# A change to a kernel

A Trainium2 kernel in raw Bass. Each change is traced through the code before it is run; then its result is given, and at the end why.

## The inputs

The reference program's inputs, by name, type and shape:

~~~text
L0_attn_x: float32 [16, 512, 256]
L0_attn_norm_w: float32 [256]
L0_attn_norm_b: float32 [256]
L0_attn_in_proj_w: float32 [1288, 256]
L0_attn_conv_w: float32 [768, 4]
L0_attn_conv_b: float32 [768]
L0_attn_dt_bias: float32 [8]
L0_attn_A_log: float32 [8]
L0_attn_D: float32 [8]
L0_attn_rms_w: float32 [512]
L0_attn_out_proj_w: float32 [256, 512]
L0_ffn_tile_sigs: float32 [8, 256]
L0_ffn_W: float32 [8, 256, 256]
L0_ffn_b: float32 [8, 256]
~~~

## The kernel

This version passes the check below. Parts that the changes do not touch are left out, as marked.

~~~python
import concourse.bass as bass
from concourse import mybir
from contextlib import ExitStack
import numpy as np
P = 128
SEQS, SEQ, DM = 16, 512, 256
TOK = SEQS * SEQ
NCH = TOK // P
CPS = SEQ // P
KT = DM // P
H, HD, NST = 8, 64, 128
DI = H * HD
ZT = DI // P
XT = (DI + 2 * NST) // P
DPROJ = 2 * DI + 2 * NST + H
TAPS = 4
# ... lines 17 to 23 stand in the diff
def program(nc, x, norm_w, norm_b, in_proj_w, conv_w, conv_b, dt_bias, A_log, D, rms_w, out_proj_w,
            tile_sigs, ffn_W, ffn_b, out):
    fp32, fp16, bf16, i32 = mybir.dt.float32, mybir.dt.float16, mybir.dt.bfloat16, mybir.dt.int32
    ACT, ALU, AX = mybir.ActivationFunctionType, mybir.AluOpType, mybir.AxisListType
    xT_d = nc.dram_tensor("xT_scratch", (SEQS, P, 2 * KT * SEQ), fp16).ap()
    cs_d = nc.dram_tensor("cs_scratch", (PARTS * H, TOK), bf16).ap()
    sorted_d = nc.dram_tensor("sorted_scratch", (FT * P, DM), fp32).ap()
    gate_d = nc.dram_tensor("gate_scratch", (FT * P, DM), fp32).ap()
    x_g = x.rearrange("b (c p) d -> b p c d", p=P)
    out_g = out.rearrange("b (c p) d -> b p c d", p=P)
    ctx = ExitStack()
    with ctx:
        def sem(name):
            return ctx.enter_context(nc.semaphore(name))
        def sbuf(stack, name, shape, dt=fp32):
            return stack.enter_context(nc.sbuf_tensor(name, shape, dt))
        bankL = ctx.enter_context(nc.psum_tensor("bankL", [P, 2 * 512], fp32))
        bank = [ctx.enter_context(nc.psum_tensor(f"bank{i}", [P, 512], fp32)) for i in range(6)]
# ... lines 42 to 48 stand in the diff
        cw = sbuf(ctx, "cw", [P, XT, TAPS])
        cb = sbuf(ctx, "cb", [P, XT])
        D_bc = sbuf(ctx, "D_bc", [P, H])
        blk = sbuf(ctx, "blk", [PARTS * H, H, P], bf16)
        maskneg = sbuf(ctx, "maskneg", [P, P], bf16)
        norm_st = sbuf(ctx, "norm_st", [P, NCH, 2])
        dt_all = sbuf(ctx, "dt_all", [P, NCH, H])
        w_all = sbuf(ctx, "w_all", [P, NCH, H])
        ea_all = sbuf(ctx, "ea_all", [P, NCH, H])
        tot_all = sbuf(ctx, "tot_all", [P, NCH, H])
        pos_all = sbuf(ctx, "pos_all", [P, NCH], i32)
# ... lines 60 to 62 left out
        sd_all = sbuf(low_stack, "sd_all", [P, NCH, 2 * H])
        mhi = sbuf(low_stack, "mhi", [P, KT, 2 * H], fp16)
        mlo = sbuf(low_stack, "mlo", [P, KT, 2 * H], fp16)
# ... lines 66 to 73 left out
        ones_b = sbuf(low_stack, "ones_b", [P, P], bf16)
        stri_b = sbuf(low_stack, "stri_b", [P, P], bf16)
        zrow = sbuf(low_stack, "zrow", [P, DM * 4])
        xg = sbuf(low_stack, "xg", [P, 4, CPS, DM])
        w_stack = ExitStack()
# ... lines 79 to 84 stand in the diff
        nbrep = sbuf(w_stack, "nbrep", [P, KT, P])
        nw64 = sbuf(w_stack, "nw64", [P, KT])
        w_stack.close()
        p1_stack = ExitStack()
        x1g = sbuf(p1_stack, "x1g", [P, 2, CPS, DM])
        xTs = sbuf(p1_stack, "xTs", [P, 2, 2, KT, SEQ], fp16)
# ... lines 91 to 95 left out
        t = [sbuf(low_stack, f"t{i}", [P, NCH * H]) for i in range(5)]
        csp = sbuf(low_stack, "csp", [P, NCH, PARTS * H], bf16)
        csT = sbuf(low_stack, "csT", [PARTS * H, TOK], bf16)
        rt = [sbuf(low_stack, f"rt{i}", [P, NCH * H]) for i in range(3)]
        ohb = sbuf(low_stack, "ohb", [P, NCH * E], bf16)
        keep = sbuf(low_stack, "keep", [P, E, NCH])
        sm = sbuf(low_stack, "sm", [P, 6, NCH])
# ... lines 103 to 106 left out
        fstage = sbuf(low_stack, "fstage", [P, E, DM])
        fw = sbuf(high_stack, "ffn_w", [P, 2, KT, E, DM], fp16)
        fb = sbuf(high_stack, "ffn_b", [P, E, DM], fp16)
        te = sbuf(high_stack, "tile_expert", [P, FT // FG], i32)
        rows_stack = ExitStack()
        xn_all = sbuf(rows_stack, "xn_all", [P, NCH, DM])
        sx = sbuf(rows_stack, "sx", [P, 4, CPS, DM])
        idx = sbuf(rows_stack, "idx", [P, 4, CPS], i32)
        rows_stack.close()
        ft = sbuf(high_stack, "ffn_x", [P, FG, DM])
        fxT = sbuf(high_stack, "ffn_xT", [P, 4, 2, KT, P], fp16)
        gt = sbuf(high_stack, "ffn_gate", [P, 4, DM])
        high_stack.close()
        low_stack.close()
        xT = sbuf(ctx, "xT", [P, 2, 2, KT, SEQ], fp16)
        vraw = sbuf(ctx, "vraw", [P, XT, TAPS - 1 + SEQ])
        xc = sbuf(ctx, "xc", [P, 2, XT, SEQ])
        sz = sbuf(ctx, "sz", [P, 2, CPS, DI])
        y = sbuf(ctx, "y", [P, 2, DI])
# ... lines 126 to 132 stand in the diff
        ms = sbuf(ctx, "ms", [P, CPS])
        rstd = sbuf(ctx, "rstd", [P, CPS])
        gidx = sbuf(ctx, "gidx", [P, 2, CPS], i32)
        sbuf(ctx, "expert_weights_rest", [P, WEIGHTS_REST])
        fo = sbuf(ctx, "fo", [P, 2, DM])
        gin = sbuf(ctx, "gin", [P, 2, CPS, DM])
        ob = sbuf(ctx, "ob", [P, CPS, DM])
        sbuf(ctx, "expert_rows_rest", [P, ROWS_REST])
        xin = sbuf(ctx, "xin", [P, 2, CPS, DM])
        csl = sbuf(ctx, "csl", [32, 2, SEQ], bf16)
        csr = sbuf(ctx, "csr", [32, 2, H, CPS, P], bf16)
        Em = sbuf(ctx, "Em", [P, 2, H, P])
        xsT = sbuf(ctx, "xsT", [P, 2, DI])
        Xdt = sbuf(ctx, "Xdt", [P, 2, DI])
        Xw = sbuf(ctx, "Xw", [P, 2, DI])
        xD = sbuf(ctx, "xD", [P, 2, DI])
# ... lines 149 to 154 stand in the diff
        wlink, bias_mm, nb_ready = sem("setup_vector_step"), sem("bias_mm"), sem("nb_ready")
        setup_done, zero_written, z_ready = sem("setup_done"), sem("zero_written"), sem("zeros_ready")
        x_loaded = [sem(f"x_loaded{r}") for r in range(4)]
        aggr_go, scatter_go, gather_go = sem("aggr_go"), sem("scatter_go"), sem("gather_go")
        stats, aggr, var_ready, rs_ready, x1_ready, xn_ready = (
            sem(n) for n in ("stats_done", "aggr_done", "var_ready", "rs_ready", "x1_ready", "xn_ready"))
        T_done, hi_ready, lo_ready, sc_done, sd_ready = (sem(n) for n in ("T_done", "hi_ready", "lo_ready", "sc_done", "sd_ready"))
        xT_stored = [sem(f"xT_stored{r}") for r in range(2)]
        vstep, softexp_in, softexp_out, a_ready, cs_mm, cs_copied, exps_done = (sem(n) for n in (
            "vstep", "softexp_in", "softexp_out", "a_ready", "cs_mm", "cs_copied", "exps_done"))
        csp_ready, csT_done, csT_evac, cs_stored = (sem(n) for n in ("csp_ready", "csT_done", "csT_evac", "cs_stored"))
        oh_ready, rank_mm, pos_ready = (sem(n) for n in ("oh_ready", "rank_mm", "pos_ready"))
        sx_loaded = [sem(f"sx_loaded{r}") for r in range(4)]
        scattered = [sem(f"scattered{r}") for r in range(4)]
        ft_loaded = [sem(f"ft_loaded{r}") for r in range(FG)]
        fT_done, fhi, flo, fmm, fsilu = (sem(n) for n in ("fT_done", "ffn_hi", "ffn_lo", "ffn_mm", "ffn_silu"))
        g_stored = [sem(f"g_stored{r}") for r in range(4)]
        main_const = sem("main_const")
        xT_loaded = [sem(f"xT_loaded{b}") for b in range(2)]
        cs_loaded = [sem(f"cs_loaded{b}") for b in range(2)]
        xin_loaded = [sem(f"xin_loaded{b}") for b in range(2)]
        g_loaded = [sem(f"g_loaded{b}") for b in range(2)]
        inproj_done, inproj_evac, tap0, conv_step, xc_ready, sz_ready = (sem(n) for n in (
# ... lines 178 to 185 stand in the diff
            "Xw_ready", "xD_ready", "Sd_ready", "yD_ready", "gated", "sq_done", "ms_ready", "rstd_ready", "gidx_ready", "xn_done"))
        out_stored = sem("out_stored")
        NW = 11
        wcols = [(i * P, min(P, DPROJ - i * P)) for i in range(NW)]
        N_SMALL = 16 * 11
        f_in = lambda r: (bank[0], bank[1], bank[4], bank[5])[r % 4][:, 0:DM]
        f_out = lambda r: (bank[2][:, 0:DM], bank[3][:, 0:DM], bankL[:, 0:DM], bankL[:, 512:512 + DM])[r % 4]
        block = ctx.enter_context(nc.Block())
        @block.sync
        def _(sp):
# ... lines 196 to 199 left out
            with nc.allow_non_contiguous_dma(reason="small vectors by channel"):
                sp.dma_start(nwb[:, 0, :], norm_w.rearrange("(k p) -> p k", p=P)).then_inc(small_loaded, 16)
                sp.dma_start(nwb[:, 1, :], norm_b.rearrange("(k p) -> p k", p=P)).then_inc(small_loaded, 16)
                sp.dma_start(rmsw[:, :], rms_w.rearrange("(k p) -> p k", p=P)).then_inc(small_loaded, 16)
# ... lines 204 to 214 left out
            def first_pass(q, more):
                for r in range(4):
                    j = 4 * q + r
                    sp.wait_ge(xn_ready, j + 1)
                    if more:
# ... lines 220 to 246 left out
            for r in range(4):
                sp.wait_ge(scattered[r], 16 * SEQS)
# ... lines 249 to 267 left out
            def main_io(s, b, first, last):
                if not last:
                    if not first:
                        sp.wait_ge(fin_step, 12 * s)
# ... lines 272 to 275 left out
                if not first:
                    sp.wait_ge(fin_step, 12 * s)
# ... lines 278 to 285 left out
            sp.wait_ge(fin_step, 12 * SEQS)
            sp.dma_start(out_g[SEQS - 1], ob[:, :, :]).then_inc(out_stored, 16)
            sp.wait_ge(out_stored, 16 * SEQS)
        @block.gpsimd
        def _(pool):
# ... lines 291 to 329 left out
            pool.tensor_copy(ident_b[:, :], ident[:, :]).then_inc(const_ready, 1)
# ... lines 331 to 336 left out
            pool.wait_ge(sd_ready, SEQS)
# ... lines 338 to 350 left out
            for r in range(4):
                pool.wait_ge(scattered[r], 16 * SEQS)
            pool.memset(csl[:, :, :], 1.0).then_inc(main_const, 1)
            def x_products(s, c):
# ... lines 355 to 357 left out
                pool.wait_ge(xsT_evac, n + 1)
                if c < CPS - 1:
                    pool.tensor_tensor(Xw[:, c % 2, :].rearrange("p (h d) -> p h d", d=HD), xs3, hb(w_of(w_all, n)), ALU.mult).then_inc(Xw_ready, 1)
                pool.tensor_tensor(xD[:, c % 2, :].rearrange("p (h d) -> p h d", d=HD), xs3, hb(D_bc[:, :]), ALU.mult).then_inc(xD_ready, 1)
                if c in (1, 2):
                    pool.wait_ge(S_ready, 3 * s + c)
                    pool.tensor_tensor(Sd[:, :].rearrange("p (h d) -> p h d", d=HD), S[:, :].rearrange("p (h d) -> p h d", d=HD),
                                       hb(w_of(tot_all, n)), ALU.mult).then_inc(Sd_ready, 1)
            def root(n, c):
                pool.wait_ge(sq_done, n + 1)
                pool.tensor_tensor(ms[:, c:c + 1], ssq[:, c:c + 1], epsc[:, :], ALU.add).then_inc(ms_ready, 1)
                pool.wait_ge(ms_ready, n + 1)
                pool.tensor_tensor(rstd[:, c:c + 1], ms[:, c:c + 1], mhalf[:, 0:1], ALU.pow).then_inc(rstd_ready, 1)
            def gather(s, b, chunks, fin):
                if chunks[0] == 0:
                    if fin is not None:
                        pool.wait_ge(fin_step, fin)
                    pool.tensor_copy(gidx[:, b, :], pos_all[:, bass.ts(s, CPS)]).then_inc(gidx_ready, 1)
                    pool.wait_ge(gidx_ready, s + 1)
                    pool.sem_inc(gather_go, 1)
                for c in chunks:
                    pool.indirect_dma_start(out=gin[:, b, c, :], out_offset=None, in_=gate_d,
                                            in_offset=bass.IndirectOffsetOnAxis(ap=gidx[:, b, c:c + 1], axis=0)).then_inc(g_loaded[b], 16)
            def main(s, b, first, more):
                for c in range(CPS):
                    n = 4 * s + c
                    if not (first and c == 0):
                        root(n - 1, (c - 1) % CPS)
                    pool.wait_ge(y_raw, n + 1)
                    if c > 0:
                        pool.tensor_tensor(y[:, c % 2, :], y[:, c % 2, :], xD[:, c % 2, :], ALU.add).then_inc(yD_ready, 1)
# ... lines 389 to 392 left out
                    pool.tensor_tensor(y[:, c % 2, :], y[:, c % 2, :], sz[:, b, c, :], ALU.mult).then_inc(gated, 1)
                    if first and c == 0:
                        for r in range(4):
                            pool.wait_ge(g_stored[r], 16 * (FT // 4))
                        gather(0, 0, (0, 1, 2, 3), None)
                    if c < CPS - 1:
# ... lines 399 to 406 stand in the diff
                main(2 * p + 1, 1, False, True)
                main(2 * p + 2, 0, False, True)
            main(SEQS - 1, 1, False, False)
            root(NCH - 1, CPS - 1)
        @block.scalar
        def _(act):
            n = 0
            for k in range(KT):
                for m, (c0, cn) in enumerate(wcols):
                    act.wait_ge(wtr_done, n + 1)
                    act.activation(wT[:, k, c0:c0 + cn], (bank[0], bank[1], bank[5])[n % 3][:, 0:cn], ACT.Copy).then_inc(wtr_evac, 1)
                    n += 1
# ... lines 419 to 425 stand in the diff
            act.activation(a_bc[:, :], a_bc[:, :], ACT.Exp).then_inc(setup_done, 1)
            def highs(q):
                for r in range(4):
                    j = 4 * q + r
                    act.wait_ge(T_done, j + 1)
                    act.wait_ge(xT_stored[r % 2], 16 * (2 * q + r // 2 + 1))
                    for k in range(KT):
                        act.activation(xTs[:, r % 2, 0, k, :], bank[2 * (r % 2) + k][:, :], ACT.Copy).then_inc(hi_ready, 1)
                    act.wait_ge(st_ready, j + 1)
                    for c in range(CPS):
                        last = act.activation(row_of(xn_all, 4 * j + c), xg[:, r, c, :], ACT.Identity, bias=st_of(norm_st, 4 * j + c, 1),
                                              scale=st_of(norm_st, 4 * j + c, 0))
# ... lines 438 to 452 left out
            for b in range(2):
                act.wait_ge(xT_stored[b], 16 * (SEQS // 2 + 1))
# ... lines 455 to 458 left out
            def evac(s, b, u, first):
                act.wait_ge(inproj_done, 10 * s + u + 1)
                if u < XT:
                    if not first:
                        act.wait_ge(conv_step, 18 * (s - 1) + 6 * (u // 2 + 1))
                    act.activation(vraw[:, u, TAPS - 1:], bank[u % 2][:, :], ACT.Identity, bias=xbias[:, u:u + 1], scale=1.0 / WS).then_inc(inproj_evac, 1)
                    act.wait_ge(inproj_evac, 10 * s + u + 1)
                    act.activation(xc[:, b, u, :], vraw[:, u, TAPS - 1:], ACT.Identity, bias=cb[:, u:u + 1],
                                   scale=cw[:, u, TAPS - 1:TAPS]).then_inc(tap0, 1)
                elif u < XT + 2:
                    act.activation(sz[:, b, u - XT, :], bank[u % 2][:, :], ACT.Copy, scale=1.0 / WS).then_inc(inproj_evac, 1)
                else:
                    act.activation(sz[:, b, u - XT, :], bank[u % 2][:, :], ACT.Silu, scale=1.0 / WS).then_inc(inproj_evac, 1)
# ... lines 472 to 478 left out
            for s in range(2):
                for u in range(XT + CPS):
                    evac(s, s, u, s == 0)
# ... lines 482 to 486 left out
            def split_hi(n, r):
                act.wait_ge(fT_done, n + 1)
                act.activation(fxT[:, r % 4, 0, :, :], f_in(r).rearrange("p (k t) -> p k t", k=KT), ACT.Copy).then_inc(fhi, 1)
            def experts(q, more, first):
                for r in range(FG):
                    n = FG * q + r
                    if more or r < FG - 2:
                        split_hi(n + 2, (r + 2) % FG)
                    act.wait_ge(fmm, n + 1)
# ... lines 496 to 510 stand in the diff
            experts(FT // FG - 1, False, False)
            def main(s, b, first, more, more2):
# ... lines 513 to 533 stand in the diff
            with act.Fori(0, SEQS // 2 - 2) as p:
                main(2 * p + 1, 1, False, True, True)
                main(2 * p + 2, 0, False, True, True)
# ... lines 537 to 542 stand in the diff
            def wl(ins):
                steps[0] += 1
                ins.then_inc(wlink, 1)
                dve.wait_ge(wlink, steps[0])
            dve.wait_ge(const_ready, 2)
            dve.wait_ge(small_loaded, 16 * 8)
            for k in range(KT):
                last = nc.vector.tensor_scalar(nbrep[:, k, :], ones[:, :], nwb[:, 1, k:k + 1], WS, ALU.mult, ALU.mult)
            last.then_inc(nb_ready, 1)
            wl(nc.vector.tensor_scalar(nw64[:, :], nwb[:, 0, :], WS, None, ALU.mult))
            dve.wait_ge(wtr_evac, 2 * NW)
            for k in range(KT):
# ... lines 555 to 560 stand in the diff
            wl(nc.vector.tensor_copy(mhi[:, :, E:2 * E], wz[:, 0, :, DPROJ - H:DPROJ]))
            wl(nc.vector.tensor_copy(mlo[:, :, E:2 * E], wz[:, 1, :, DPROJ - H:DPROJ]))
            dve.wait_ge(bias_mm, 1)
            wl(nc.vector.tensor_copy(zbias[0:64, :], bank[2][0:64, :]))
            wl(nc.vector.tensor_tensor(zbias[32:64, :], bank[2][32:64, :], zbias[32:64, :], ALU.subtract))
            wl(nc.vector.tensor_copy(xbias[:, :], bank[3][:, 0:XT]))
            wl(nc.vector.scalar_tensor_tensor(dtb[:, :], bank[4][:, 0:H], 1.0 / WS, dtb[:, :], ALU.mult, ALU.add))
            dve.wait_ge(setup_done, 1)
            nc.vector.tensor_scalar(a_bc[:, :], a_bc[:, :], -1.0, None, ALU.mult).then_inc(setup_done, 1)
# ... lines 570 to 574 left out
            def low(j, r):
                dve.wait_ge(hi_ready, 2 * (j + 1))
                for k in range(KT):
                    last = nc.vector.tensor_tensor(xTs[:, r % 2, 1, k, :], bank[2 * (r % 2) + k][:, :], xTs[:, r % 2, 0, k, :], ALU.subtract)
# ... lines 579 to 583 left out
            def norm(q, first, last_q):
                for r in range(4):
# ... lines 586 to 592 left out
                    nc.vector.tensor_scalar(var2[:, r % 2, :, 0:1], mv[:, r % 2, :, 1:2], EPS, None, ALU.add)
                    nc.vector.tensor_scalar(var2[:, r % 2, :, 1:2], mv[:, r % 2, :, 1:2], 1.0 + EPS, EPS * EPS, ALU.mult, ALU.add).then_inc(var_ready, 1)
# ... lines 595 to 605 left out
                    nc.vector.scalar_tensor_tensor(norm_st[:, bass.ts(j, CPS), 1:2], mv[:, r % 2, :, 0:1], -1.0, rs2[:, r % 2, :, 0:1], ALU.mult, ALU.mult).then_inc(st_ready, 1)
# ... lines 607 to 623 left out
            dve.wait_ge(sd_ready, SEQS)
# ... lines 625 to 649 left out
            for b in range(2):
                dve.wait_ge(xT_stored[b], 16 * (SEQS // 2 + 1))
            link(nc.vector.tensor_scalar(c3(t[0][:, :]), sd_all[:, :, H:2 * H], 1.0 / WS, None, ALU.mult))
            link(nc.vector.tensor_tensor(c3(t[0][:, :]), c3(t[0][:, :]), bc(dtb[:, :]), ALU.add))
            nc.vector.scalar_tensor_tensor(t[1][:, :], t[0][:, :], -1.0, t[0][:, :], ALU.mult, ALU.min).then_inc(softexp_in, 1)
# ... lines 655 to 676 left out
            nc.vector.tensor_tensor(c3(t[0][:, :]), dt_all[:, :, :], bc(a_bc[:, :]), ALU.mult).then_inc(a_ready, 1)
# ... lines 678 to 687 left out
            nc.vector.tensor_tensor(part(2), c3(t[3][:, :]), c3(t[4][:, :]), ALU.subtract).then_inc(csp_ready, 1)
# ... lines 689 to 700 left out
            for k in range(KT):
                dve.wait_ge(fw_loaded[k], 16)
                fl(nc.vector.tensor_scalar(f2(fw[:, 0, k, :, :]), f2(fstage[:, :, :]), WS, None, ALU.mult))
                nc.vector.scalar_tensor_tensor(f2(fw[:, 1, k, :, :]), f2(fstage[:, :, :]), WS, f2(fw[:, 0, k, :, :]), ALU.mult, ALU.subtract).then_inc(fw_split, 1)
            def split_bias():
                dve.wait_ge(fb_loaded, 16)
                fl(nc.vector.tensor_scalar(f2(fb[0:64, :, :]), f2(fstage[0:64, :, :]), WS, None, ALU.mult))
                nc.vector.scalar_tensor_tensor(f2(fb[32:64, :, :]), f2(fstage[32:64, :, :]), WS, f2(fb[32:64, :, :]), ALU.mult, ALU.subtract).then_inc(fw_ready, 1)
            def conv(s, b, g, part):
                for tap, i in ((1, 0), (1, 1), (2, 0), (2, 1), (3, 0), (3, 1))[3 * part:3 * part + 3]:
# ... lines 711 to 715 left out
                    nc.vector.scalar_tensor_tensor(xc[:, b, m, :], vraw[:, m, TAPS - 1 - tap:TAPS - 1 - tap + SEQ],
                                                   cw[:, m, TAPS - 1 - tap:TAPS - tap], xc[:, b, m, :], ALU.mult, ALU.add).then_inc(conv_step, 1)
# ... lines 718 to 727 left out
            def lows(q):
                for r in range(FG):
                    n = FG * q + r
                    dve.wait_ge(fhi, n + 1)
                    nc.vector.tensor_tensor(fxT[:, r % 4, 1, :, :], f_in(r).rearrange("p (k t) -> p k t", k=KT),
                                            fxT[:, r % 4, 0, :, :], ALU.subtract).then_inc(flo, 1)
            h3 = lambda a: a.rearrange("p (h d) -> p h d", d=HD)
            hb = lambda a: a.unsqueeze(2).to_broadcast([P, H, HD])
            def front(n, c):
                dve.wait_ge(exp_done, n + 1)
                dve.wait_ge(B_done, n + 1)
                nc.vector.scalar_tensor_tensor(Em[:, c % 2, :, :], Em[:, c % 2, :, :], 1.0, bank[3][:, 0:P].unsqueeze(1).to_broadcast([P, H, P]),
                                               ALU.min, ALU.mult).then_inc(M_ready, 1)
                nc.vector.tensor_copy(BT[:, :], bank[3][:, P:2 * P]).then_inc(B_evac, 1)
                dve.wait_ge(xsT_evac, n + 1)
                nc.vector.tensor_tensor(h3(Xdt[:, c % 2, :]), h3(xsT[:, c % 2, :]), hb(w_of(dt_all, n)), ALU.mult).then_inc(X_ready, 1)
            for r in range(4):
                dve.wait_ge(scattered[r], 16 * SEQS)
# ... lines 746 to 749 left out
            front(0, 0)
            with dve.Fori(1, FT // FG) as q:
                lows(q)
            def finish(s, b, c):
# ... lines 754 to 771 stand in the diff
                    if c > 0:
                        dve.wait_ge(yoff_done, 3 * s + c)
                        nc.vector.tensor_tensor(h3(yo[:, :]), h3(bank[5][:, :]), hb(w_of(ea_all, n)), ALU.mult).then_inc(yo_ready, 1)
                        dve.wait_ge(yd_done, n + 1)
                        dve.wait_ge(yo_ready, 3 * s + c)
                        nc.vector.tensor_tensor(y[:, c % 2, :], bank[4][:, :], yo[:, :], ALU.add).then_inc(y_raw, 1)
                    else:
# ... lines 779 to 784 stand in the diff
                            nc.vector.tensor_copy(S[:, :], bank[5][:, :]).then_inc(S_ready, 1)
# ... lines 786 to 807 stand in the diff
            with dve.Fori(0, SEQS // 2 - 1) as p:
# ... lines 809 to 814 stand in the diff
            mm, tr = nc.tensor.matmul, nc.tensor.transpose
            pe.wait_ge(const_ready, 1)
            pe.wait_ge(w_loaded, 64)
            n = 0
            for k in range(KT):
                for m, (c0, cn) in enumerate(wcols):
                    if n >= 3:
                        pe.wait_ge(wtr_evac, n - 2)
                    tr((bank[0], bank[1], bank[5])[n % 3][:, 0:cn], wrow[0:cn, m, k * P:(k + 1) * P], ident[0:cn, 0:cn]).then_inc(wtr_done, 1)
                    n += 1
            for kc in range(ZT):
                pe.wait_ge(wtr_evac, n - 2)
                for m in range(KT):
                    last = tr((bank[0], bank[1], bank[5])[n % 3][:, m * P:(m + 1) * P], worow[:, m, kc * P:(kc + 1) * P], ident[:, :])
                last.then_inc(wtr_done, 1)
                n += 1
            pe.wait_ge(wtr_evac, n - 2)
            for k in range(KT):
                last = tr((bank[0], bank[1], bank[5])[n % 3][:, k * E:(k + 1) * E], sig[0:E, k * P:(k + 1) * P], ident[0:E, 0:E])
            last.then_inc(wtr_done, 1)
            pe.wait_ge(nb_ready, 1)
            pe.wait_ge(wtr_evac, 2 * NW)
            for k in range(KT):
                mm(bank[2][:, :], nbrep[:, k, :], wT[:, k, 0:DI], start=(k == 0), stop=(k == KT - 1))
            for m in range(XT):
                for k in range(KT):
                    mm(bank[3][:, m:m + 1], wT[:, k, DI + m * P:DI + (m + 1) * P], nwb[:, 1, k:k + 1], start=(k == 0), stop=(k == KT - 1))
            for k in range(KT):
                last = mm(bank[4][:, 0:H], nbrep[:, k, :], wT[:, k, DPROJ - H:DPROJ], start=(k == 0), stop=(k == KT - 1))
            last.then_inc(bias_mm, 1)
            pe.wait_ge(setup_done, 2)
            def scores(j, r):
                pe.wait_ge(lo_ready, j + 1)
                for c in range(CPS):
                    o = (r % 2) * 512 + c * 2 * H
                    terms = [(xTs[:, r % 2, a, k, c * P:(c + 1) * P], w[:, k, :]) for k in range(KT) for a, w in ((0, mhi), (1, mhi), (0, mlo))]
# ... lines 851 to 869 left out
            mm(bankL[:, 512:1024], ones_b[:, :], ohb[:, :], start=True, stop=True).then_inc(rank_mm, 1)
# ... lines 871 to 881 left out
            def in_proj(s, b, u, first):
                if u == 0:
                    pe.wait_ge(xT_loaded[b], 8 * (s - b) + 16)
                if not (first and u < 2):
                    pe.wait_ge(inproj_evac, 10 * s + u - 1)
                o = bank[u % 2][:, :]
                i = 0
                if u >= XT:
                    mm(o, pick[:, :], zbias[:, :], start=True, stop=False)
                for k in range(KT):
                    for a, w in ((0, 0), (1, 0), (0, 1)):
                        i += 1
                        if u < XT:
                            last = mm(o, wz[:, w, k, DI + u * P:DI + (u + 1) * P], xT[:, b, a, k, :], start=(i == 1), stop=(i == 3 * KT))
                        else:
                            c = u - XT
                            last = mm(o, xT[:, b, a, k, c * P:(c + 1) * P], wz[:, w, k, 0:DI], start=False, stop=(i == 3 * KT))
                last.then_inc(inproj_done, 1)
            pe.wait_ge(exps_done, 2)
            for s in range(2):
                for u in range(XT + CPS):
                    in_proj(s, s, u, s == 0)
# ... lines 904 to 906 left out
            def transposes(n, r, q):
                pe.wait_ge(ft_loaded[r], 16 * (q + 1))
                for k in range(KT):
                    last = tr(f_in(r)[:, k * P:(k + 1) * P], ft[:, r, k * P:(k + 1) * P], ident[:, :])
                last.then_inc(fT_done, 1)
            def experts(q, more, first):
                word = nc.tensor.value_load(te[0:1, bass.ds(q, 1)], min_val=0, max_val=E ** FG - 1)
                for r in range(FG):
# ... lines 915 to 917 left out
                    elif more:
# ... lines 919 to 921 left out
                    if not (first and r < 4):
                        pe.wait_ge(fsilu, n - 3)
                    o = f_out(r)
                    mm(o, pick[:, :], fb[:, bass.ds(e, 1), :].rearrange("p e d -> p (e d)"), start=True, stop=False)
                    terms = [(k, a, w) for k in range(KT) for a, w in ((0, 0), (1, 0), (0, 1))]
                    for i, (k, a, w) in enumerate(terms):
                        last = mm(o, fxT[:, r % 4, a, k, :], fw[:, w, k, bass.ds(e, 1), :].rearrange("p e d -> p (e d)"),
                                  start=False, stop=(i == len(terms) - 1))
                    last.then_inc(fmm, 1)
            def x_by_token(n, b, c, s, head):
                if c == 0:
# ... lines 933 to 940 stand in the diff
            def decay(n, b, c, s, head):
                if not head:
                    pe.wait_ge(exp_done, n)
                if c == 0:
                    pe.wait_ge(cs_loaded[b], 16 * (s - b) + 32)
                for half in range(2):
                    hs = slice(half * 4, half * 4 + 4)
                    o = bankL[:, half * 512:(half + 1) * 512]
                    mm(o, csl[0:PARTS * H + PARTS, b, c * P:(c + 1) * P], csr[0:PARTS * H + PARTS, b, hs, c, :], start=True, stop=False)
                    last = mm(o, ident_b[:, :], maskneg[:, :].unsqueeze(1).to_broadcast([P, 4, P]), start=False, stop=True)
                last.then_inc(L_done, 1)
            def CB(n, b, c, head):
                tok = slice(c * P, (c + 1) * P)
                if not head:
                    pe.wait_ge(B_evac, n)
                mm(bank[3][:, 0:P], xc[:, b, ZT, tok], xc[:, b, ZT + 1, tok], start=True, stop=True)
                tr(bank[3][:, P:2 * P], xc[:, b, ZT, tok], ident[:, :]).then_inc(B_done, 1)
# ... lines 958 to 962 left out
            x_by_token(0, 0, 0, 0, True)
            CB(0, 0, 0, True)
            pe.wait_ge(exp_done, 1)
            pe.wait_ge(xsT_evac, 1)
            pe.wait_ge(B_evac, 1)
            with pe.Fori(1, FT // FG - 1) as q:
# ... lines 969 to 991 stand in the diff
                        c_state()
                    pe.wait_ge(X_ready, n + 1)
                    pe.wait_ge(M_ready, n + 1)
                    for h in range(H):
                        last = mm(bank[4][:, h * HD:(h + 1) * HD], Em[:, c % 2, h, :], Xdt[:, c % 2, h * HD:(h + 1) * HD], start=True, stop=True)
# ... lines 997 to 1002 stand in the diff
                        pe.wait_ge(Xw_ready, 3 * s + c + 1)
# ... lines 1004 to 1034 stand in the diff
                main(2 * p + 2, 0, False, True, True)
# ... lines 1036 to 1041 stand in the diff
    if c == CPS - 1:
        return [(2, b, u) for u in (0, 1)] if more2 else []
    return [(1, 1 - b, u) for u in ((2, 3, 4), (5, 6, 7), (8, 9))[c]] if more and not first else []
def first_chunk(first, c):
    return first and c == 0
def w_of(a, n):
    return a[:, bass.ds(n, 1), :].rearrange("p o h -> p (o h)") if not isinstance(n, int) else a[:, n, :]
def st_of(a, n, k):
    return a[:, bass.ds(n, 1), k:k + 1].rearrange("p o k -> p (o k)") if not isinstance(n, int) else a[:, n, k:k + 1]
def row_of(a, n):
    return a[:, bass.ds(n, 1), :].rearrange("p o d -> p (o d)") if not isinstance(n, int) else a[:, n, :]
_INS = ["L0_attn_x", "L0_attn_norm_w", "L0_attn_norm_b", "L0_attn_in_proj_w", "L0_attn_conv_w", "L0_attn_conv_b", "L0_attn_dt_bias",
        "L0_attn_A_log", "L0_attn_D", "L0_attn_rms_w", "L0_attn_out_proj_w", "L0_ffn_tile_sigs", "L0_ffn_W", "L0_ffn_b"]
def kernel(**inputs):
# ... lines 1056 to 1063 left out
    out = nc.dram_tensor("out_0", (SEQS, SEQ, DM), mybir.dt.float32, kind="ExternalOutput").ap()
# ... lines 1065 to 1067 left out
~~~

## The check

Each version is built for the chip and then run in the instruction-level simulator with its race detector on. The run must end, and the outputs must be finite and agree with the reference within bounds. A version can fail by a data race, a semaphore race, a deadlock, NaN or inf, wrong values, a read of memory that it has not written, or a refusal by the build. The simulator fills memory that was never written with NaN and refuses most reads of bytes that still belong to an earlier tile.

## Change 1, to the kernel above

~~~diff
--- before.py
+++ after.py
@@ -17,7 +17,7 @@
 E = 8
 FT = NCH + E
 FG = 8
-WEIGHTS_REST, ROWS_REST = 2384 + 2048, 1024
+WEIGHTS_REST, ROWS_REST = 2384 + 1536, 1024
 EPS = 1e-5
 WS = 64.0
 PARTS = 3
@@ -42,7 +42,7 @@
         ident = sbuf(ctx, "ident", [P, P])
         ident_b = sbuf(ctx, "ident_b", [P, P], bf16)
         wz = sbuf(ctx, "w_in", [P, 2, KT, DPROJ], fp16)
-        wo = sbuf(ctx, "w_out", [P, ZT, DM])
+        wo = sbuf(ctx, "w_out", [P, 2, ZT, DM], fp16)
         zbias = sbuf(ctx, "zbias", [P, DI], fp16)
         pick = sbuf(ctx, "pick", [P, P], fp16)
         xbias = sbuf(ctx, "xbias", [P, XT])
@@ -79,6 +79,7 @@
         wrow = sbuf(w_stack, "wrow", [P, 11, DM])
         wT = sbuf(w_stack, "wT", [P, KT, DPROJ])
         worow = sbuf(w_stack, "worow", [P, KT, DI])
+        wo32 = sbuf(w_stack, "wo32", [P, ZT, DM])
         rmsw = sbuf(w_stack, "rmsw", [P, ZT])
         sig = sbuf(w_stack, "sig", [P, DM])
         neg = sbuf(w_stack, "neg", [P, KT, E])
@@ -126,7 +127,8 @@
         yo = sbuf(ctx, "yo", [P, DI])
         S = sbuf(ctx, "S", [P, DI])
         Sd = sbuf(ctx, "Sd", [P, DI])
-        yT = sbuf(ctx, "yT", [P, ZT, P])
+        yT = sbuf(ctx, "yT", [P, 2, DI], fp16)
+        yn = sbuf(ctx, "yn", [P, DI])
         ysq = sbuf(ctx, "ysq", [P, DI])
         xn = sbuf(ctx, "xn", [P, CPS, DM])
         ssq = sbuf(ctx, "ssq", [P, CPS])
@@ -149,6 +151,7 @@
         BT = sbuf(ctx, "BT", [P, NST])
         w_loaded, small_loaded, fw_loaded = sem("w_loaded"), sem("small_loaded"), [sem("fw_loaded0"), sem("fw_loaded1")]
         fb_loaded, fw_split, fstep, fw_ready, st_ready = (sem(n) for n in ("fb_loaded", "fw_split", "ffn_weight_step", "fw_ready", "st_ready"))
+        yT_lo, yn_ready = sem("yT_lo"), sem("yn_ready")
         te_ready, vraw_ready = sem("te_ready"), sem("vraw_ready")
         const_ready, pstep = sem("const_ready"), sem("pool_setup_step")
         wtr_done, wtr_evac = sem("wtr_done"), sem("wtr_evac")
@@ -178,8 +181,8 @@
             "inproj_done", "inproj_evac", "tap0_ready", "conv_step", "xc_ready", "sz_ready"))
         xsT_done, xsT_evac, L_done, exp_done, B_done, B_evac, G_done = (sem(n) for n in (
             "xsT_done", "xsT_evac", "L_done", "exp_done", "B_done", "B_evac", "G_done"))
-        yoff_done, yd_done, snew_done, yT_done, yT_evac, o_done = (sem(n) for n in (
-            "yoff_done", "yd_done", "snew_done", "yT_done", "yT_evac", "o_done"))
+        yoff_done, yd_done, snew_done, yT_done, yT_hi, o_done = (sem(n) for n in (
+            "yoff_done", "yd_done", "snew_done", "yT_done", "yT_hi", "o_done"))
         X_ready, M_ready, yo_ready, y_raw, S_ready, fin_step = (sem(n) for n in (
             "X_ready", "M_ready", "yo_ready", "y_raw", "S_ready", "fin_step"))
         Xw_ready, xD_ready, Sd_ready, yD_ready, gated, sq_done, ms_ready, rstd_ready, gidx_ready, xn_done = (sem(n) for n in (
@@ -399,8 +402,8 @@
                         x_products(s, c + 1)
                     elif more:
                         x_products(s + 1, 0)
-                    if more and c > 0:
-                        gather(s + 1, 1 - b, ((), (0,), (1,), (2, 3))[c], None if first else 12 * s)
+                    if more and c > 1:
+                        gather(s + 1, 1 - b, ((0, 1), (2, 3))[c - 2], None if first else 12 * s)
             x_products(0, 0)
             main(0, 0, True, True)
             with pool.Fori(0, SEQS // 2 - 1) as p:
@@ -419,7 +422,7 @@
             act.wait_ge(small_loaded, 16 * 8)
             for kc in range(ZT):
                 act.wait_ge(wtr_done, n + 1)
-                act.activation(wo[:, kc, :], (bank[0], bank[1], bank[5])[n % 3][:, 0:DM], ACT.Identity, scale=rmsw[:, kc:kc + 1]).then_inc(wtr_evac, 1)
+                act.activation(wo32[:, kc, :], (bank[0], bank[1], bank[5])[n % 3][:, 0:DM], ACT.Identity, scale=rmsw[:, kc:kc + 1]).then_inc(wtr_evac, 1)
                 n += 1
             act.wait_ge(wtr_done, n + 1)
             act.activation(neg[:, :, :], (bank[0], bank[1], bank[5])[n % 3][:, 0:KT * E].rearrange("p (k e) -> p k e", e=E), ACT.Copy).then_inc(wtr_evac, 1)
@@ -496,15 +499,23 @@
                     if not (first and r < 4):
                         act.wait_ge(g_stored[r % 4], 16 * (2 * q + r // 4))
                     act.activation(gt[:, r % 4, :], f_out(r), ACT.Silu, scale=1.0 / WS).then_inc(fsilu, 1)
-            def front(n, c):
+            def exponential(n, c):
                 act.wait_ge(L_done, n + 1)
                 act.activation(Em[:, c % 2, :, :].rearrange("p h l -> p (h l)"), bankL[:, :], ACT.Exp).then_inc(exp_done, 1)
+            def x_by_token(n, c):
                 act.wait_ge(xsT_done, n + 1)
                 act.activation(xsT[:, c % 2, :], bank[2][:, :], ACT.Copy).then_inc(xsT_evac, 1)
+            def y_over_rms(n, c):
+                act.wait_ge(rstd_ready, n + 1)
+                act.activation(yn[:, :], y[:, c % 2, :], ACT.Identity, scale=rstd[:, c:c + 1]).then_inc(yn_ready, 1)
+            def y_high(n):
+                act.wait_ge(yT_done, n + 1)
+                act.activation(yT[:, 0, :], bank[2][:, :], ACT.Copy).then_inc(yT_hi, 1)
             split_hi(0, 0)
             split_hi(1, 1)
             experts(0, True, True)
-            front(0, 0)
+            exponential(0, 0)
+            x_by_token(0, 0)
             experts(1, True, False)
             with act.Fori(2, FT // FG - 1) as q:
                 experts(q, True, False)
@@ -513,21 +524,29 @@
                 for c in range(CPS):
                     n = 4 * s + c
                     now = units(c, b, first, more, more2)
-                    if c < CPS - 1 or more:
-                        front(n + 1, (c + 1) % CPS)
+                    front_now = c < CPS - 1 or more
+                    if front_now:
+                        exponential(n + 1, (c + 1) % CPS)
+                    if not first_chunk(first, c):
+                        y_over_rms(n - 1, (c - 1) % CPS)
+                    if front_now:
+                        x_by_token(n + 1, (c + 1) % CPS)
                     if c == 2 and now:
                         silu_z(s + 1, 1 - b)
-                    for ds, bb, u in now:
+                    before = 2 if c == CPS - 1 else 1
+                    for ds, bb, u in now[:before]:
                         evac(s + ds, bb, u, False)
+                    if not first_chunk(first, c):
+                        y_high(n - 1)
+                    for ds, bb, u in now[before:]:
+                        evac(s + ds, bb, u, False)
+                    if not first:
+                        act.wait_ge(fin_step, 3 * (n - 3))
                     if c == 0:
-                        if not first:
-                            act.wait_ge(fin_step, 12 * s)
                         act.wait_ge(xin_loaded[b], 8 * (s - b) + 16)
                     act.activation(xn[:, c, :], xin[:, b, c, :], ACT.Identity, bias=st_of(norm_st, n, 1), scale=st_of(norm_st, n, 0)).then_inc(xn_done, 1)
                     act.wait_ge(gated, n + 1)
                     act.activation(ysq[:, :], y[:, c % 2, :], ACT.Square, scale=float(DI ** -0.5), accum_out=ssq[:, c:c + 1]).then_inc(sq_done, 1)
-                    act.wait_ge(yT_done, n + 1)
-                    act.activation(yT[:, :, :].rearrange("p k t -> p (k t)"), bank[2][:, :], ACT.Copy).then_inc(yT_evac, 1)
                     if c == 2 and now:
                         silu_x(s + 1, 1 - b)
             main(0, 0, True, True, True)
@@ -537,6 +556,8 @@
             main(SEQS - 3, 1, False, True, True)
             main(SEQS - 2, 0, False, True, False)
             main(SEQS - 1, 1, False, False, False)
+            y_over_rms(NCH - 1, CPS - 1)
+            y_high(NCH - 1)
         @block.vector
         def _(dve):
             steps = [0]
@@ -555,6 +576,9 @@
                 wl(nc.vector.tensor_scalar(wz[:, 0, k, :], wT[:, k, :], nw64[:, k:k + 1], None, ALU.mult))
                 wl(nc.vector.scalar_tensor_tensor(wz[:, 1, k, :], wT[:, k, :], nw64[:, k:k + 1], wz[:, 0, k, :], ALU.mult, ALU.subtract))
             dve.wait_ge(wtr_evac, 2 * NW + ZT + 1)
+            wl(nc.vector.tensor_scalar(wo[:, 0, :, :], wo32[:, :, :], WS, None, ALU.mult))
+            wl(nc.vector.scalar_tensor_tensor(wo[:, 1, :, :].rearrange("p k d -> p (k d)"), wo32[:, :, :].rearrange("p k d -> p (k d)"),
+                                              WS, wo[:, 0, :, :].rearrange("p k d -> p (k d)"), ALU.mult, ALU.subtract))
             wl(nc.vector.tensor_scalar(mhi[:, :, 0:E], neg[:, :, :], 0.0, None, ALU.is_gt))
             wl(nc.vector.tensor_scalar(neg[:, :, :], neg[:, :, :], 0.0, None, ALU.is_lt))
             wl(nc.vector.tensor_tensor(mhi[:, :, 0:E], mhi[:, :, 0:E], neg[:, :, :], ALU.subtract))
@@ -754,18 +778,20 @@
                 n = 4 * s + c
                 i = c % 2
                 dve.wait_ge(o_done, n + 1)
-                dve.wait_ge(rstd_ready, n + 1)
                 dve.wait_ge(xn_done, n + 1)
                 if c == 0:
                     dve.wait_ge(g_loaded[b], 32 * (s - b) + 64)
                     dve.wait_ge(xin_loaded[b], 8 * (s - b) + 16)
                     if not (isinstance(s, int) and s == 0):
                         dve.wait_ge(out_stored, 16 * s)
-                nc.vector.scalar_tensor_tensor(fo[:, i, :], bank[5][:, 0:DM], rstd[:, c:c + 1], xn[:, c, :], ALU.mult, ALU.add).then_inc(fin_step, 1)
+                nc.vector.scalar_tensor_tensor(fo[:, i, :], bank[3][:, 2 * P:], 1.0 / WS, xn[:, c, :], ALU.mult, ALU.add).then_inc(fin_step, 1)
                 dve.wait_ge(fin_step, 3 * n + 1)
                 nc.vector.tensor_tensor(fo[:, i, :], fo[:, i, :], gin[:, b, c, :], ALU.mult).then_inc(fin_step, 1)
                 dve.wait_ge(fin_step, 3 * n + 2)
                 nc.vector.tensor_tensor(ob[:, c, :], fo[:, i, :], xin[:, b, c, :], ALU.add).then_inc(fin_step, 1)
+            def y_low(n):
+                dve.wait_ge(yT_hi, n + 1)
+                nc.vector.tensor_tensor(yT[:, 1, :], bank[2][:, :], yT[:, 0, :], ALU.subtract).then_inc(yT_lo, 1)
             def main(s, b, first, more):
                 for c in range(CPS):
                     n = 4 * s + c
@@ -779,6 +805,11 @@
                         dve.wait_ge(yd_done, n + 1)
                         dve.wait_ge(xD_ready, n + 1)
                         nc.vector.tensor_tensor(y[:, c % 2, :], bank[4][:, :], xD[:, c % 2, :], ALU.add).then_inc(y_raw, 1)
+                    if not (first and c < 2):
+                        if c < 2:
+                            finish(s - 1, 1 - b, c + 2)
+                        else:
+                            finish(s, b, c - 2)
                     if c < CPS - 1:
                         dve.wait_ge(snew_done, 3 * s + c + 1)
                         if c == 0:
@@ -786,22 +817,15 @@
                         else:
                             dve.wait_ge(Sd_ready, 2 * s + c)
                             nc.vector.tensor_tensor(S[:, :], bank[5][:, :], Sd[:, :], ALU.add).then_inc(S_ready, 1)
-                    nxt = c < CPS - 1 or more
                     conv_now = more and c < 3 and not first
-                    late = c == CPS - 1
-                    if late and not first_chunk(first, c):
-                        finish(s, b, c - 1)
-                    if nxt:
+                    if c < CPS - 1 or more:
                         front(n + 1, (c + 1) % CPS)
                     if conv_now:
                         conv(s + 1, 1 - b, c, 0)
                         if c == 2:
                             conv(s + 1, 1 - b, c, 1)
-                    if not late and not first_chunk(first, c):
-                        if c == 0:
-                            finish(s - 1, 1 - b, CPS - 1)
-                        else:
-                            finish(s, b, c - 1)
+                    if not first_chunk(first, c):
+                        y_low(n - 1)
                     if conv_now and c < 2:
                         conv(s + 1, 1 - b, c, 1)
             main(0, 0, True, True)
@@ -809,6 +833,8 @@
                 main(2 * p + 1, 1, False, True)
                 main(2 * p + 2, 0, False, True)
             main(SEQS - 1, 1, False, False)
+            y_low(NCH - 1)
+            finish(SEQS - 1, 1, CPS - 2)
             finish(SEQS - 1, 1, CPS - 1)
         @block.tensor
         def _(pe):
@@ -933,8 +959,8 @@
                     pe.wait_ge(xc_ready, s + 1)
                 if not head:
                     pe.wait_ge(xsT_evac, n)
-                    if not (isinstance(n, int) and n < 2):
-                        pe.wait_ge(yT_evac, n - 1)
+                    if not (isinstance(n, int) and n < 3):
+                        pe.wait_ge(yT_lo, n - 2)
                 for k in range(ZT):
                     last = tr(bank[2][:, k * P:(k + 1) * P], xc[:, b, k, c * P:(c + 1) * P], ident[:, :])
                 last.then_inc(xsT_done, 1)
@@ -969,23 +995,22 @@
                 experts(q, True, False)
             experts(FT // FG - 1, False, False)
             pe.wait_ge(fsilu, FT)
-            def yT_in(n, c):
-                pe.wait_ge(gated, n + 1)
+            def y_by_channel(n):
+                pe.wait_ge(yn_ready, n + 1)
                 for k in range(ZT):
-                    last = tr(bank[2][:, k * P:(k + 1) * P], y[:, c % 2, k * P:(k + 1) * P], ident[:, :])
+                    last = tr(bank[2][:, k * P:(k + 1) * P], yn[:, k * P:(k + 1) * P], ident[:, :])
                 last.then_inc(yT_done, 1)
             def out_proj(n):
-                pe.wait_ge(yT_evac, n + 1)
-                for k in range(ZT):
-                    last = mm(bank[5][:, 0:DM], yT[:, k, :], wo[:, k, :], start=(k == 0), stop=(k == ZT - 1))
+                pe.wait_ge(yT_lo, n + 1)
+                terms = [(k, a, w) for k in range(ZT) for a, w in ((0, 0), (1, 0), (0, 1))]
+                for i, (k, a, w) in enumerate(terms):
+                    last = mm(bank[3][:, 2 * P:], yT[:, a, k * P:(k + 1) * P], wo[:, w, k, :], start=(i == 0), stop=(i == len(terms) - 1))
                 last.then_inc(o_done, 1)
             def main(s, b, first, more, more2):
                 for c in range(CPS):
                     n = 4 * s + c
                     tok = slice(c * P, (c + 1) * P)
                     def c_state():
-                        if not (first and c < 2):
-                            pe.wait_ge(fin_step, 3 * (n - 2) + 1)
                         pe.wait_ge(S_ready, 3 * s + c)
                         mm(bank[5][:, :], xc[:, b, ZT + 1, tok], S[:, :], start=True, stop=True).then_inc(yoff_done, 1)
                     if c in (1, 2):
@@ -997,6 +1022,10 @@
                     last.then_inc(yd_done, 1)
                     if c == 3:
                         c_state()
+                    if not (first and c < 2):
+                        pe.wait_ge(B_evac, n + 1)
+                        out_proj(n - 2)
+                    now = units(c, b, first, more, more2)
                     if c < CPS - 1:
                         decay(n + 1, b, c + 1, s, False)
                         x_by_token(n + 1, b, c + 1, s, False)
@@ -1004,31 +1033,29 @@
                         pe.wait_ge(B_evac, n + 1)
                         if c > 0:
                             pe.wait_ge(yo_ready, 3 * s + c)
-                        elif not first:
-                            pe.wait_ge(fin_step, 3 * (n - 2) + 1)
                         mm(bank[5][:, :], BT[:, :], Xw[:, c % 2, :], start=True, stop=True).then_inc(snew_done, 1)
-                        CB(n + 1, b, c + 1, False)
                     elif more:
                         decay(n + 1, 1 - b, 0, s + 1, False)
-                    now = units(c, b, first, more, more2)
+                        for ds, bb, u in now[:1]:
+                            in_proj(s + ds, bb, u, False)
+                        x_by_token(n + 1, 1 - b, 0, s + 1, False)
+                    if c < CPS - 1 or more:
+                        if not (first and c < 2):
+                            pe.wait_ge(fin_step, 3 * (n - 2) + 1)
+                        CB(n + 1, b if c < CPS - 1 else 1 - b, (c + 1) % CPS, False)
                     if c < CPS - 1:
                         for ds, bb, u in now[:1]:
                             in_proj(s + ds, bb, u, False)
-                        now = now[1:]
+                    else:
+                        for ds, bb, u in now[1:]:
+                            in_proj(s + ds, bb, u, False)
                     if not first_chunk(first, c):
-                        if c < CPS - 1:
-                            pe.wait_ge(S_ready, 3 * s + c + 1)
-                        else:
-                            pe.wait_ge(yo_ready, 3 * s + c)
-                        out_proj(n - 1)
-                    if c == CPS - 1 and more:
-                        x_by_token(n + 1, 1 - b, 0, s + 1, False)
-                        CB(n + 1, 1 - b, 0, False)
-                    for ds, bb, u in now:
-                        in_proj(s + ds, bb, u, False)
-                    if c < CPS - 1 or more:
-                        pe.wait_ge(xsT_evac, n + 2)
-                    yT_in(n, c)
+                        if c < CPS - 1 or more:
+                            pe.wait_ge(xsT_evac, n + 2)
+                        y_by_channel(n - 1)
+                    if c < CPS - 1:
+                        for ds, bb, u in now[1:]:
+                            in_proj(s + ds, bb, u, False)
             main(0, 0, True, True, True)
             with pe.Fori(0, SEQS // 2 - 2) as p:
                 main(2 * p + 1, 1, False, True, True)
@@ -1036,6 +1063,9 @@
             main(SEQS - 3, 1, False, True, True)
             main(SEQS - 2, 0, False, True, False)
             main(SEQS - 1, 1, False, False, False)
+            y_by_channel(NCH - 1)
+            pe.wait_ge(fin_step, 3 * (NCH - 3) + 1)
+            out_proj(NCH - 2)
             pe.wait_ge(fin_step, 3 * (NCH - 2) + 1)
             out_proj(NCH - 1)
 def units(c, b, first, more, more2):
~~~

### Trace

1. Hunks in order.
 - WEIGHTS_REST drops 512 floats; `wo` becomes two fp16 halves; `wo32` is added to w_stack; `yT` becomes two fp16 halves; `yn` is new; sems `yT_lo`, `yn_ready`, `yT_hi` are new.
 - Pool: gathers move to c = 2, 3.
 - ScalarE: `wo32` evacuation, split `front`, new `y_over_rms` and `y_high`, a changed `fin_step` wait, and a tail.
 - VectorE: the `wo` split, `finish` reads bank[3] and lags by two chunks, `y_low`, and a tail.
 - TensorE: `x_by_token` waits `yT_lo`, `y_by_channel` reads `yn`, `out_proj` goes to bank[3] columns 256:512, a reordered `main`, and a new tail.

2. Space. `wo` was 4*256*4 = 4096 B and is 2*4*256*2 = 4096 B. `yT` was 2048 B and is 2*512*2 = 2048 B. `yn` adds 2048 B and the padding gives back 512*4 = 2048 B, so `fo` and everything after it keep their offsets. `yn` is written only after the experts loop on ScalarE. `wo32` takes 4096 B of a setup stack and is read before `setup_done`, which TensorE awaits before the first pass. This closes.

3. Setup writers. `wo32` is written by the four kc evacuations, and VectorE reads it after `wtr_evac, 2 * NW + ZT + 1`, which includes them. Both halves of `wo` are written under `wl`. The scale WS is divided out by `1.0 / WS` in `finish`. Closes.

4. bank[3] now holds CB in columns 0:256 and the projection in 256:512. Can TensorE write there while VectorE reads? In chunk n, `pe.wait_ge(B_evac, n + 1)` stands before `out_proj(n - 2)`, so front(n)'s reads are over. CB(n+1) waits `fin_step, 3 * (n - 2) + 1`, the first op of finish(n-2), the one that reads the bank. The Trainium skill's PSUM page says `first_mm` clears the bank's bits, not its data; the 12 projection matmuls run with no other group between them, so sums survive. n = 0 and 1 have no projection. Closes.

5. bank[5]. c_state lost its `fin_step` wait. At c = 0, snew follows chunk n-1's yo read; `X_ready, n + 1` comes from front(n), issued by VectorE after that read. At c = 1 to 3, c_state waits `S_ready`, whose op read the last state. Closes.

6. bank[2] in the loop. x_by_token(m) waits `xsT_evac, m` and `yT_lo, m - 2`. With m = 3 (chunk 2), yT_lo >= 1 means y_low(0) is done, and y_by_channel(0) was the last y write, in chunk 1. y_by_channel(n-1) then waits `xsT_evac, n + 2`. In chunk 63 there is no x_by_token, but out_proj(61) waits yT_lo >= 62, so y_low(61) is over before y_by_channel(62) writes. Closes for the loop.

7. yT in the loop. ScalarE's y_high(n-1) overwrites `yT[:, 0, :]` after `yT_done, n`. TensorE issues out_proj(n-2) earlier in the same chunk than y_by_channel(n-1); the TensorE page says matmuls complete in program order, so yT_done = n means the projection has read yT. Chunk 2: out_proj(0), then y_by_channel(1), then y_high(1). The order of those two calls is what protects yT.

8. Buffers y, yn, rstd, xn. y(n+2) is written after y_low(n) in VectorE order, which follows yn_ready. yn(n) is written after y_high(n-1), which waited on the transposes. xn for chunk n waits `fin_step, 3 * (n - 3)`, that is finish(n-4). Closes.

9. Gathers and cycles. gather(s+1) at c = 2 waits `12 * s`, met by finish(s-1, 3) in chunk 4s+1, before y_raw of 4s+2. In c = 3 TensorE does one in_proj, then x_by_token; ScalarE takes x_by_token before the two evacs, and inproj_evac needs only earlier chunks. No cycle shows. The inner lines of `main_io` are left out, but the printed wait of 12*s is met by chunk 4s+1.

10. The tail, NCH = 64. TensorE: `y_by_channel(NCH - 1)`, then `pe.wait_ge(fin_step, 3 * (NCH - 3) + 1)`, then `out_proj(NCH - 2)`. Compared with step 7, the order is reversed: the transposes of 63 precede the projection of 62. What, then, keeps y_high(63) off yT while out_proj(62) reads it? y_high(63) waits only `yT_done, 64`, incremented by y_by_channel(63), which is issued ahead of out_proj(62). out_proj(62) waits yT_lo >= 63 and fin_step >= 184. Nothing makes ScalarE wait for o_done.

11. The other accesses in the same tail. y_by_channel(63) waits `yn_ready, 64`. That comes from root(63), from sq_done 64, from gated 64, from y_raw 64. VectorE incremented y_raw before finish(61) and y_low(62). So y_low(62), which reads bank[2] and yT[0], has no order with the transposes of 63 into bank[2]. The PSUM page makes a TensorE write against a VectorE read of one bank and quadrant a collision. Also y_low(63) writes `yT[:, 1, :]` after yT_hi 64 only, and stands before `finish(SEQS - 1, 1, CPS - 2)`, whose o_done wait would have covered it.

12. Could an earlier wait cover step 10? ScalarE's last fin_step wait, in chunk 63, is 3*60 = 180, finish(59). `rstd_ready, 64` comes from pool, which waits on nothing from out_proj(62). The suspicion stands: yT[0] for chunk 62 can be overwritten with chunk 63 while being projected.

13. Weighing. The loop holds, and no deadlock or build refusal is seen. The tail has unordered accesses to bank[2] and yT on every schedule as far as semaphores go; wrong values for chunk 62 would be the consequence, but the race detector should meet the unordered pair first. The forecast is a data race.

Verdict before the run: it fails with a data race (chance of passing: 4 in 100).

### Result

The version failed with a data race.

~~~text
PsumBankConflict: PSUM bank conflict (core 0): PE WRITE(bank2) and the earlier DVE READ(bank2) both use PSUM bank 4, partitions 0-31, and nothing orders them: the earlier instruction is DVE instruction #1354 and engine PE is only synchronized with DVE instructions through #1350.
Prior Instruction I-3965 : DVE TensorTensor wait:S[yT_hi]>=63 out=[dt.float16@yT_set+512:[[1024, 128], [1, 512]]] in=[dt.float32@bank2_set:[[512, 128], [1, 512]], dt.float16@yT_set:[[1024, 128], [1, 512]]] op=AluOpType.subtract  update:S[yT_lo]++1
Current Instruction I-7255 :  PE Matmult wait:S[yn_ready]>=64 out=[dt.float32@bank2_set:[[512, 128], [1, 128]]] in=[dt.float32@ident_set:[[128, 128], [1, 128]], dt.float32@yn_set:[[512, 128], [1, 128]]] start_tensor_calc=True stop_tensor_calc=True is_transpose=True tile_size=(128, 128) tile_position=(0, 0) 
~~~

## Trying a fix

Step 11 found it: the VectorE read is y_low(62) (`yT_hi` >= 63), and the TensorE write to bank2 is y_by_channel(63) (`yn_ready` >= 64). The tail must project 62 first; its `yT_lo` >= 63 wait also cures step 10's yT overwrite.

~~~diff
--- before.py
+++ after.py
@@ -1064,7 +1064,7 @@
             main(SEQS - 2, 0, False, True, False)
             main(SEQS - 1, 1, False, False, False)
-            y_by_channel(NCH - 1)
             pe.wait_ge(fin_step, 3 * (NCH - 3) + 1)
             out_proj(NCH - 2)
+            y_by_channel(NCH - 1)
             pe.wait_ge(fin_step, 3 * (NCH - 2) + 1)
             out_proj(NCH - 1)
~~~

The wait for `yT_lo` >= 63 now precedes the transposes of 63, and `yT_done` = 64 follows the projection of 62, protecting both yT halves. VectorE supplies `fin_step` 184 and `yT_lo` 63 inside chunk 63 without needing the last transposes, so no cycle arises. Counts and space stay the same. The last steps, finish(62) and finish(63), may not have run before the failure; a hidden fault there is the small remaining risk. Chance of passing: 94 in 100.

The patched version passed the check.

The run confirms the reordered tail (not run on a chip). It cures the fault and gives up only the early transposes of 63; the printed loop needs no such mend. The try says "its `yT_lo` >= 63 wait also cures step 10's yT overwrite". That wait orders bank2. `yT` is protected because `yT_done` 64 now follows the projection. "must project 62 first" is too strong: separate waits could order both.

## Why change 1 failed

Two engines may not touch one PSUM bank and quadrant unordered; the rule is in the Trainium skill's PSUM page. That page reports a hardware error and mostly wrong read data when such accesses overlap, so results on a chip can be wrong; whether they overlap there was not tried. Before the change, in each chunk after the first, `out_proj(n - 1)` waited for `yT_evac`, ScalarE's read of bank[2], ahead of `yT_in(n, c)`.

The trace in hindsight. Step 11 decided it: `y_low(62), which reads bank[2] and yT[0], has no order with the transposes of 63 into bank[2]` is the reported pair. Step 10 found a second fault from the same call order; the message does not name it, and the patched version removes it too.

Step 2 says "so `fo` and everything after it keep their offsets"; the printed sizes agree, 2048 B added and 2048 B returned. Step 9 could not see the left-out lines of `main_io` and argued from the printed wait. The patched version ran to its end, which settles the doubt about a cycle. Steps 7 and 12 hold as well.

To carry over. When a software pipeline is shifted by a stage, check the drain after the loop as its own code: a call there can lose the waits that neighbouring loop calls, here `out_proj`, supplied before the same bank was rewritten.
